# A change to a kernel

A Trainium2 kernel in Tile for eight cores. Each change is traced through the code before it is run; then its result is given, and at the end why.

## The inputs

From the reference program:

~~~python
kernel_name = 'mk_macaron_d1_jaxref_r8_27e66d'
~~~

The reference program's inputs, by name, type and shape, before any split over the cores:

~~~text
L0_attn_x: bfloat16 [8, 256, 256]
L0_attn_w_q: bfloat16 [256, 256]
L0_attn_w_k: bfloat16 [256, 256]
L0_attn_w_v: bfloat16 [256, 256]
L0_attn_w_o: bfloat16 [256, 256]
L0_attn_gate: bfloat16 [1]
L0_attn_memories: bfloat16 [4, 256, 256]
L0_attn_memory_norms: bfloat16 [4, 256]
L0_ffn_w_gate: bfloat16 [256, 64]
L0_ffn_w_shared_up: bfloat16 [256, 128]
L0_ffn_w_shared_down: bfloat16 [64, 256]
L0_ffn_w_up: bfloat16 [64, 256, 64]
L0_ffn_w_down: bfloat16 [64, 32, 256]
~~~

## The kernel

This version passes the check below.

~~~python
import concourse.tile as tile
from concourse import bass, mybir
from concourse.replica_groups import get_cc_xor_peer_info
from contextlib import ExitStack
BF = mybir.dt.bfloat16
F32 = mybir.dt.float32
ACT = mybir.ActivationFunctionType
OP = mybir.AluOpType
AX = mybir.AxisListType
GROUPS = [list(range(8))]
def input_shard_spec():
    return {"L0_attn_x": (("core_a", "core_b", "hbm"), None, None)}
class K:
    def __init__(self, tc, ins, outs):
        self.turn = 0
        self.tc, self.nc, self.outs = tc, tc.nc, outs
        self.ins = {k: v[tuple(slice(None) for _ in v.shape)] for k, v in ins.items()}
    def ps(self, shape, dtype=F32, name="ps", b=None):
        if b is None:
            k, self.turn = self.turn, (self.turn + 1) % 8
        else:
            k = (self.base + b) % 8
        return self.psum.tile(shape, dtype, name=name, tag=f"b{k}")
    def mm(self, out, lhsT, rhs, start, stop=True):
        return self.nc.tensor.matmul(out, lhsT, rhs, start=start, stop=stop, skip_group_check=True)
    def loads(self):
        nc, ins = self.nc, self.ins
        W = self.wp
        self.x0 = W.tile([128, 2, 256], BF, name="x0")
        nc.sync.dma_start(out=self.x0[:], in_=ins["L0_attn_x"].flatten_outer_dims().rearrange("(t p) c -> p t c", p=128))
        self.wg = W.tile([128, 2, 64], BF, name="wg")
        nc.scalar.dma_start(out=self.wg[:], in_=ins["L0_ffn_w_gate"].rearrange("(p j) e -> p j e", j=2))
        self.wut, self.wu, self.wd = [], [], []
        up = ins["L0_ffn_w_up"].rearrange("(a e) (p j) h -> a p e (j h)", a=2, j=4)
        for q in range(8):
            if q % 2 == 0:
                t2 = W.tile([128, 8, 4, 64], BF, name=f"wu{q}")
                for a in range(2):
                    nc.sync.dma_start(out=t2[64 * a:64 * a + 64].rearrange("p e j h -> p e (j h)"), in_=up[a, :, 4 * q:4 * q + 8, :])
            self.wut.append(t2[:, 4 * (q % 2):4 * (q % 2) + 4])
            self.wu.append(W.tile([128, 4, 2, 4, 32], BF, name=f"wr{q}"))
        self.wsu = W.tile([128, 4, 128], BF, name="wsu")
        for a in range(2):
            nc.sync.dma_start(out=self.wsu[64 * a:64 * a + 64], in_=ins["L0_ffn_w_shared_up"].rearrange("(p j) e -> p j e", j=4))
        self.wsd = W.tile([128, 256], BF, name="wsd")
        nc.vector.memset(self.wsd[64:128, :], 0.0)
        nc.sync.dma_start(out=self.wsd[0:64, :], in_=ins["L0_ffn_w_shared_down"])
        down = ins["L0_ffn_w_down"].rearrange("(a q e) h c -> a (e h) q c", a=2, e=4)
        for q in range(2):
            t = W.tile([128, 2, 4, 256], BF, name=f"wd{q}")
            for a in range(2):
                nc.sync.dma_start(out=t[:, a], in_=down[a, :, 4 * q:4 * q + 4, :])
            self.wd.append(t)
        self.wn = {n: W.tile([128, 2, 256], BF, name="n" + n) for n in ("w_q", "w_k", "w_v", "w_o")}
        for n in ("w_q", "w_k", "w_v"):
            self.load_weight(n)
        self.gate = W.tile([128, 1], BF, name="gate")
        nc.sync.dma_start(out=self.gate[:], in_=ins["L0_attn_gate"].unsqueeze(0).to_broadcast([128, 1]))
        self.nrm = W.tile([4, 256], BF, name="nrm")
        nc.sync.dma_start(out=self.nrm[:], in_=ins["L0_attn_memory_norms"])
        self.mem = W.tile([128, 4, 2, 256], BF, name="mem")
    def load_weight(self, n):
        pat = "(p t) c -> p t c" if n == "w_o" else "(t p) c -> p t c"
        self.nc.sync.dma_start(out=self.wn[n][:], in_=self.ins["L0_attn_" + n].rearrange(pat, p=128))
    def load_attention(self):
        self.load_weight("w_o")
        self.nc.sync.dma_start(out=self.mem[:], in_=self.ins["L0_attn_memories"].rearrange("m (t p) e -> p m t e", p=128))
    def relay(self, q):
        eng = self.nc.gpsimd if q in (1, 3, 5, 6, 7) else self.nc.vector
        for v in range(2):
            eng.tensor_copy(out=self.wu[q][:, :, v], in_=self.wut[q][:, :, :, 32 * v:32 * v + 32].rearrange("p e j h -> p j e h"))
    def consts(self):
        nc, C = self.nc, self.cp
        g = nc.gpsimd
        U32 = mybir.dt.uint32
        self.junk = C.tile([128, 512], BF, name="junk")
        nc.vector.memset(self.junk[:].bitcast(U32), 0x3C003C00)
        self.pid = nc.vector.partition_id()
        self.eps = C.tile([128, 1], F32, name="eps")
        nc.vector.memset(self.eps[:], 1e-5)
        self.eps4 = C.tile([128, 1], F32, name="eps4")
        nc.vector.memset(self.eps4[:], 4e-5)
        self.neg1 = C.tile([128, 1], F32, name="neg1")
        nc.vector.memset(self.neg1[:], -1.0)
        one = C.tile([128, 128], F32, name="one")
        g.memset(one[:], 1.0)
        self.ones32 = one
        self.mean32 = C.tile([128, 128], F32, name="mean32")
        nc.vector.memset(self.mean32[:], 1.0 / 256)
        self.id32 = C.tile([128, 128], F32, name="id32")
        g.affine_select(out=self.id32[:], in_=one[:], pattern=[[-1, 128]], compare_op=OP.is_equal, fill=0.0, base=0, channel_multiplier=1)
        tri = C.tile([8, 8], BF, name="tri")
        g.affine_select(out=tri[:], in_=one[0:8, 0:8], pattern=[[1, 8]], compare_op=OP.is_gt, fill=0.0, base=0, channel_multiplier=-1)
        self.id = C.tile([128, 128], BF, name="idb")
        g.tensor_copy(out=self.id[:], in_=self.id32[:])
        self.id2 = C.tile([128, 128], BF, name="id2")
        nc.vector.tensor_scalar_mul(out=self.id2[:], in0=self.id32[:], scalar1=2.0)
        self.um = C.tile([128, 257], BF, name="um")
        g.memset(self.um[:, 128:257], 1.0)
        g.affine_select(out=self.um[:, 0:128], in_=one[:], pattern=[[1, 128]], compare_op=OP.is_gt, fill=0.0, base=0, channel_multiplier=-1)
        self.onesb = self.um[:, 256:257]
        self.tri = tri
        self.wm = C.tile([32, 2, 256], BF, name="wm")
        self.negb = C.tile([128, 128], BF, name="negb")
        nc.vector.memset(self.negb[:], -1.0)
        self.hs = C.tile([128, 256], BF, name="hs")
        nc.vector.memset(self.hs[64:128, :], 0.0)
    def consts2(self):
        nc, C = self.nc, self.cp
        g = nc.gpsimd
        U32 = mybir.dt.uint32
        one = self.ones32
        NEG = -1.0e9
        zero = C.tile([128, 128], BF, name="zero")
        g.memset(zero[:], 0.0)
        self.mqk = C.tile([128, 128], BF, name="mqk")
        self.mkq = C.tile([128, 128], BF, name="mkq")
        g.affine_select(out=self.mqk[:], in_=zero[:], pattern=[[-1, 128]], compare_op=OP.is_ge, fill=NEG, base=0, channel_multiplier=1)
        g.affine_select(out=self.mkq[:], in_=zero[:], pattern=[[1, 128]], compare_op=OP.is_ge, fill=NEG, base=0, channel_multiplier=-1)
        self.aug = C.tile([128, 1], F32, name="aug")
        a4 = C.tile([128, 4], F32, name="a4")
        g.affine_select(out=a4[:], in_=one[:, 0:4], pattern=[[-32, 4]], compare_op=OP.is_equal, fill=0.0, base=-16, channel_multiplier=1)
        self.a4 = a4
        self.wqp = C.tile([128, 2, 16, 32], BF, name="wqp")
        g.memset(self.wqp[:].bitcast(U32), 0)
        self.wkp = C.tile([128, 2, 16, 32], BF, name="wkp")
        g.memset(self.wkp[:].bitcast(U32), 0)
        self.negm = [C.tile([128, n, 4, 32], BF, name=f"negm{k}") for k, n in enumerate((4, 2, 2))]
        for t in self.negm:
            g.memset(t[:].bitcast(U32), 0)
        self.vaug = C.tile([128, 2, 16, 17], BF, name="vaug")
        g.memset(self.vaug[:, :, :, 16], 1.0)
    def bank(self, dtype=F32, name="b", b=None):
        return self.ps([128, 512 if dtype == F32 else 1024], dtype, name=name, b=b)[:]
    def busy(self, p, n):
        for k in range(n):
            self.mm(p, self.id[:], self.junk[:, 0:p.shape[-1]], start=True)
    def warm(self, n):
        p = self.bank(name="wu")
        for k in range(n):
            self.mm(p, self.junk[:, 0:128], self.junk[:], start=(k == 0))
    def attn_weights(self, names, b=None):
        nc, C = self.nc, self.cp
        ps = {}
        for n in names:
            src = self.wn[n]
            q = self.bank(BF, name="wT", b=b)
            p = q[:, 0:512].rearrange("p (j c) -> p j c", j=2)
            for j in range(2):
                for t in range(2):
                    blk = src[:, t, j::2] if n != "w_o" else src[:, t, j * 128:(j + 1) * 128]
                    nc.tensor.transpose(p[:, j, t * 128:(t + 1) * 128], blk, self.id[:])
            if n == "w_v":
                self.nT = C.tile([128, 2, 4], BF, name="nT")
                self.nTs = C.tile([128, 2, 4], BF, name="nTs")
                for t in range(2):
                    nc.tensor.transpose(q[:, 512 + 4 * t:516 + 4 * t], self.nrm[:, t * 128:(t + 1) * 128], self.id[0:4, 0:4])
                norms = q[:, 512:520].rearrange("p (t m) -> p t m", t=2)
            ps[n] = p
        def evacuate():
            for n, p in ps.items():
                if n == "w_q":
                    self.wqT = C.tile([128, 2, 256], BF, name="wqT")
                    nc.scalar.activation(out=self.wqp[:, :, :, 0:16], in_=p.rearrange("p j (h d) -> p j h d", d=16), func=ACT.Copy, scale=0.25)
                    nc.scalar.copy(out=self.wqT[:], in_=p)
                elif n == "w_k":
                    nc.scalar.copy(out=self.wkp[:, :, :, 0:16], in_=p.rearrange("p j (h d) -> p j h d", d=16))
                elif n == "w_v":
                    self.wvT = C.tile([128, 2, 256], BF, name="wvT")
                    nc.scalar.copy(out=self.wvT[:], in_=p)
                    nc.scalar.copy(out=self.nT[:], in_=norms)
                    nc.scalar.activation(out=self.nTs[:], in_=norms, func=ACT.Copy, scale=1.0 / 256)
                else:
                    self.woT = C.tile([128, 2, 256], BF, name="woT")
                    nc.scalar.copy(out=self.woT[:].rearrange("p j (c t) -> p j t c", t=2), in_=p.rearrange("p j (t c) -> p j t c", t=2))
        return evacuate
    def gates(self):
        nc, C = self.nc, self.cp
        self.g = C.tile([128, 2], F32, name="g")
        nc.scalar.activation(out=self.g[:, 0:1], in_=self.gate[:], func=ACT.Exp, scale=-1.0)
        nc.scalar.activation(out=self.g[:, 1:2], in_=self.gate[:], func=ACT.Exp, scale=1.0)
    def finish_gates(self):
        nc = self.nc
        nc.vector.tensor_reduce(out=self.aug[:], in_=self.a4[:], axis=AX.X, op=OP.add)
        nc.vector.tensor_scalar_add(out=self.g[:], in0=self.g[:], scalar1=1.0)
        nc.vector.reciprocal(out=self.g[:], in_=self.g[:])
    def stats(self, x, t):
        nc, S = self.nc, self.sp
        if t == 0:
            self.st = S.tile([128, 2, 6], F32, name="st")
            self.mv = S.tile([128, 2, 2], F32, name="mv")
            self.rs = S.tile([128, 2], F32, name="rs")
        nc.vector.bn_stats(out=self.st[:, t, :], in_=x)
        nc.vector.bn_aggr(out=self.mv[:, t, :], in_=self.st[:, t, :])
    def rstd(self, t, eps=None):
        nc = self.nc
        nc.scalar.activation(out=self.rs[:, t:t + 1], in_=self.mv[:, t, 1:2], func=ACT.Ln, bias=(eps or self.eps)[:])
        nc.scalar.activation(out=self.rs[:, t:t + 1], in_=self.rs[:, t:t + 1], func=ACT.Exp, scale=-0.5)
    def xhat(self, out, x, mv, rs, t):
        self.nc.vector.tensor_scalar(out=out, in0=x, scalar1=mv[:, t, 0:1], scalar2=rs[:, t:t + 1], op0=OP.subtract, op1=OP.mult)
    def raw_transpose(self, x, first):
        nc, S = self.nc, self.sp
        if first:
            p = self.bank(BF, name="xr")
            for t in range(2):
                for j in range(2):
                    nc.tensor.transpose(p[:, 256 * j + 128 * t:256 * j + 128 * t + 128], x[:, t, j::2], self.id[:])
            xr = S.tile([128, 2, 256], BF, name="xr")
            nc.scalar.copy(out=xr[:], in_=p[:, 0:512].rearrange("p (j c) -> p j c", j=2))
            return xr
        xr = S.tile([128, 2, 256], F32, name="xr32")
        ps = [self.bank(name="xr") for t in range(2)]
        for t in range(2):
            for j in range(2):
                nc.tensor.transpose(ps[t][:, 128 * j:128 * j + 128], x[:, t, j::2], self.id32[:])
        for t in range(2):
            nc.scalar.copy(out=xr[:, :, t * 128:(t + 1) * 128], in_=ps[t][:, 0:256].rearrange("p (j c) -> p j c", j=2))
        return xr
    def norm_ffn(self, x):
        nc, S = self.nc, self.sp
        xnb = S.tile([128, 2, 256], BF, name="xnb")
        xT = S.tile([128, 4, 256], BF, name="xT")
        pb = [self.bank(BF, name="xTp") for t in range(2)]
        for t in range(2):
            self.xhat(xnb[:, t], x[t], self.mv, self.rs, t)
            for j in range(4):
                for a in range(2):
                    nc.tensor.transpose(pb[t][64 * a:64 * a + 64, 128 * j:128 * j + 128], xnb[:, t, j::4], self.id[:])
        for t in range(2):
            nc.scalar.copy(out=xT[:, :, t * 128:(t + 1) * 128], in_=pb[t][:, 0:512].rearrange("p (j c) -> p j c", j=4))
        self.nrs = S.tile([128, 2], F32, name="nrs")
        nc.gpsimd.tensor_scalar_mul(out=self.nrs[:], in0=self.rs[:], scalar1=-1.0)
        return xT
    def norm_attn(self, acc, x1):
        nc, S = self.nc, self.sp
        xn = [S.tile([128, 256], BF, name=f"xna{t}") for t in range(2)]
        xT = [S.tile([128, 2, 128], BF, name=f"xTa{t}") for t in range(2)]
        def hat(t):
            self.xhat(xn[t][:], acc[t], self.mv, self.rs, t)
        def half(t):
            nc.vector.tensor_scalar_mul(out=x1[:, t, :], in0=acc[t], scalar1=0.5)
        def transpose(t, p=None):
            p = self.bank(BF, name="xTp", b=7) if p is None else p
            for j in range(2):
                nc.tensor.transpose(p[:, 128 * j:128 * j + 128], xn[t][:, j::2], self.id[:])
            nc.scalar.copy(out=xT[t][:], in_=p[:, 0:256].rearrange("p (j c) -> p j c", j=2))
        return hat, half, transpose, xT
    def logits(self, xr, first, between=None):
        nc, S = self.nc, self.sp
        b = self.bank(name="gate")
        lg = b[:, 0:128].rearrange("p (t e) -> p t e", t=2)
        if first:
            self.ncs = self.cp.tile([128, 64], F32, name="ncs")
            for j in range(2):
                self.mm(b[:, 128:192], self.negb[:], self.wg[:, j, :], start=(j == 0))
        for t in range(2):
            for j in range(2):
                self.mm(lg[:, t, :], xr[:, j, t * 128:(t + 1) * 128] if first else xr[t][:, j, :], (self.wg if first else self.wg32)[:, j, :], start=(not first and t == 0 and j == 0))
        xT = between() if between else None
        if first:
            self.relay(0)
            self.relay(1)
            nc.vector.tensor_copy(out=self.ncs[:], in_=b[:, 128:192])
        z = S.tile([128, 2, 64], F32, name="z")
        for t in range(2):
            nc.vector.scalar_tensor_tensor(out=z[:, t, :], in0=self.ncs[:], scalar=self.mv[:, t, 0:1], in1=lg[:, t, :], op0=OP.mult, op1=OP.add)
        return (xT, z) if between else z
    def open_counts(self, li):
        allc = self.sp.tile([8, 64], BF, name=f"allc{li}")
        stack = ExitStack()
        cc = stack.enter_context(self.tc.collective(replica_groups=GROUPS, shared_outs=[allc[:]], sems=1))
        self.counts = (allc, stack, cc)
    def ffn(self, x, z, xT, li, out_dt, tail):
        nc, S = self.nc, self.sp
        first = li == 0
        allc, stack, cc = self.counts
        nrs = self.nrs
        banks = {}
        h = [S.tile([128, 2, 256], BF, name=f"h{kk}") for kk in range(8)]
        def up(kk, t=None):
            if kk not in banks:
                banks[kk] = [self.bank(name=f"up{a}") for a in range(2)]
            ps, wu = banks[kk], self.wu[kk]
            c0, c1 = (0, 256) if t is None else (128 * t, 128 * t + 128)
            for gv in range(2):
                for j in range(4):
                    for a in range(2):
                        r = slice(64 * a, 64 * a + 64)
                        self.mm(ps[a][:, 256 * gv + c0:256 * gv + c1], wu[r, j, gv].rearrange("p e h -> p (e h)"), xT[r, j, c0:c1], start=(gv == 0 and j == 0 and t != 1), stop=(j == 3))
        def silu(kk, direct=False):
            sg = S.tile([128, 2, 256], BF, name="sg", bufs=3)
            for a in range(2):
                nc.scalar.activation(out=sg[:, a], in_=banks[kk][a][:, 0:256], func=ACT.Silu)
                if direct:
                    nc.vector.tensor_mul(out=h[kk][:, a], in0=sg[:, a], in1=banks[kk][a][:, 256:512])
            if direct:
                return
            vb = S.tile([128, 2, 256], BF, name="vb", bufs=3)
            for a in range(2):
                nc.scalar.copy(out=vb[:, a], in_=banks[kk][a][:, 256:512])
            nc.vector.tensor_mul(out=h[kk][:], in0=sg[:], in1=vb[:])
        if not first:
            self.second()
            up(0, 0)
        s = S.tile([128, 2, 64], F32, name="s")
        top = S.tile([128, 2, 8], F32, name="top")
        mask = S.tile([128, 2, 64], BF, name="mask")
        ws = S.tile([128, 2, 64], F32, name="ws")
        den = S.tile([128, 2], F32, name="den")
        w = S.tile([128, 2, 64], BF, name="w")
        for t in range(2):
            nc.vector.max(out=top[:, t, :], in_=z[:, t, :])
        for t in range(2):
            nc.vector.tensor_scalar(out=mask[:, t, :], in0=z[:, t, :], scalar1=top[:, t, 5:6], scalar2=None, op0=OP.is_ge)
        def count():
            cp = self.bank(name="cp")[0:1, 0:64]
            for t in range(2):
                self.mm(cp, self.onesb, mask[:, t, :], start=(t == 0))
            cnt = S.tile([1, 64], BF, name=f"cnt{li}")
            nc.vector.tensor_copy(out=cnt[:], in_=cp)
            inc = cc.remote_dma_broadcast_einops(allc[:], cnt[:], remote_sem=cc.sems[0], repeat="R p f -> S (R p) f")
            return inc
        if not first:
            inc = count()
            self.keep()
        for t in range(2):
            nc.scalar.activation(out=s[:, t, :], in_=z[:, t, :], func=ACT.Exp, scale=nrs[:, t:t + 1])
        nc.scalar.activation(out=s[:], in_=s[:], func=ACT.Ln, bias=1.0)
        nc.scalar.activation(out=s[:], in_=s[:], func=ACT.Exp, scale=-1.0)
        nc.scalar.preload_act_table_set("silu_and_others")
        up(0, None if first else 1)
        if first:
            inc = count()
        if first:
            self.relay(2)
            self.relay(3)
            self.relay(5)
            self.relay(6)
        up(1)
        for t in range(2):
            nc.vector.scalar_tensor_tensor(out=ws[:, t, :], in0=z[:, t, :], scalar=top[:, t, 5:6], in1=s[:, t, :], op0=OP.is_ge, op1=OP.mult, accum_out=den[:, t:t + 1])
        nc.vector.reciprocal(out=den[:], in_=den[:])
        for t in range(2):
            nc.vector.tensor_scalar_mul(out=w[:, t, :], in0=ws[:, t, :], scalar1=den[:, t:t + 1])
        if first:
            self.relay(4)
        wbs = S.tile([128, 8, 2, 256], BF, name="wbs")
        def capacity():
            cc.wait_inc(cc.sems[0], inc, acquire=[allc[:]])
            stack.close()
            if tail is not None:
                tail(None, None)
            for a in range(2):
                self.mm(self.pp[0:32, 256 * a:256 * a + 256], allc[:, 32 * a:32 * a + 32], self.ind[:].to_broadcast([8, 256]), start=False)
            wm = self.wm
            nc.vector.scalar_tensor_tensor(out=wm[:].rearrange("e a c -> e (a c)"), in0=self.pp[0:32, :], scalar=128.0, in1=self.pws[:], op0=OP.is_lt, op1=OP.mult)
            for kk in range(8):
                (nc.gpsimd if kk in (1, 4, 7) else nc.sync).dma_start(out=wbs[:, kk].rearrange("p a c -> p (a c)"), in_=wm[4 * kk:4 * kk + 4].rearrange("e a c -> e (a c)").unsqueeze(1).to_broadcast([4, 32, 512]))
            if first:
                self.load_attention()
                self.consts2()
        def keep_weights():
            self.pws = S.tile([32, 512], F32, name="pws")
            nc.scalar.copy(out=self.pws[:], in_=self.pw[0:32, :])
        def position():
            self.pp, self.pw = pp, pw = [self.bank(name=n) for n in ("pp", "pw")]
            for a in range(2):
                e, c = slice(32 * a, 32 * a + 32), 256 * a
                self.mm(pp[0:32, c:c + 256], mask[:, 0, e], self.um[:, 0:256], start=(a == 0), stop=False)
                self.mm(pp[0:32, c + 128:c + 256], mask[:, 1, e], self.um[:, 0:128], start=False, stop=False)
                for t in range(2):
                    self.mm(pw[0:32, c + 128 * t:c + 128 * t + 128], w[:, t, e], self.id[:], start=(a == 0 and t == 0))
        if not first:
            position()
            silu(0, True)
            keep_weights()
            capacity()
        up(2)
        if first:
            silu(0, True)
        if first:
            position()
        silu(1, True)
        if first:
            keep_weights()
        up(3)
        if first:
            self.relay(7)
            self.wg32 = self.cp.tile([128, 2, 64], F32, name="wg32")
            nc.gpsimd.tensor_copy(out=self.wg32[:], in_=self.wg[:])
            self.ind = self.cp.tile([8, 1], BF, name="ind")
            nc.vector.tensor_copy(out=self.ind[:], in_=self.tri[:, bass.ds(self.pid, 1)])
        silu(2, True)
        if first:
            capacity()
        up(4)
        def weigh(kk):
            (nc.gpsimd if not first and kk in (0, 2, 4) else nc.vector).tensor_mul(out=h[kk][:], in0=h[kk][:], in1=wbs[:, kk])
        silu(3, True)
        up(5)
        silu(4, True)
        up(6)
        weigh(0)
        silu(5)
        up(7)
        weigh(1)
        silu(6)
        weigh(2)
        self.base = self.turn
        sh = [self.bank(name=f"sh{a}") for a in range(2)]
        for j in range(4):
            for a in range(2):
                r = slice(64 * a, 64 * a + 64)
                self.mm(sh[a][0:64, 0:256], self.wsu[r, j, 64 * a:64 * a + 64], xT[r, j, :], start=(j == 0), stop=(j == 3))
        weigh(3)
        silu(7)
        if first:
            evacuate = self.attn_weights(["w_k", "w_q", "w_v"])
        acc = [self.bank(name=f"acc{t}")[:, 0:256] for t in range(2)]
        sgs = S.tile([64, 256], BF, name="sgs")
        nc.scalar.activation(out=sgs[:], in_=sh[1][0:64, 0:256], func=ACT.Silu)
        nc.scalar.preload_act_table_set("natural_log_exp_and_others")
        if first:
            self.gates()
            evacuate()
        for kk in (4, 5, 6):
            weigh(kk)
        nc.vector.tensor_mul(out=self.hs[0:64, :], in0=sgs[:], in1=sh[0][0:64, 0:256])
        weigh(7)
        if first:
            for t in range(2):
                self.mm(acc[t], self.id2[:], x[:, t, :], start=True, stop=False)
        def down(kk, t):
            for m in range(2):
                self.mm(acc[t], h[kk][:, m, t * 128:(t + 1) * 128], self.wd[kk // 4][:, m, kk % 4, :], start=(not first and kk == 0 and m == 0), stop=(kk == 7 and m == 1))
        y = S.tile([128, 2, 256], out_dt, name=f"y{li}")
        for t in range(2):
            for kk in range(8):
                down(kk, t)
                if kk == 6:
                    self.mm(acc[t], self.hs[:, t * 128:(t + 1) * 128], self.wsd[:], start=False, stop=False)
                if t == 1 and kk == 6 and first:
                    norm[2](0)
            if first:
                if t == 0:
                    pre = [self.ps([128, 4, 128], name="sc", b=k) for k in (0, 1, 4)]
                    blocks = self.mqk[:].unsqueeze(1).to_broadcast([128, 4, 128])
                    nc.vector.tensor_copy(out=pre[0][:], in_=blocks)
                if t == 1:
                    self.attn_weights(["w_o"], 5)()
                self.stats(acc[t], t)
                self.rstd(t, self.eps4)
                if t == 0:
                    self.finish_gates()
                    norm = self.norm_attn(acc, y)
                    norm[0](0)
                    norm[1](0)
                    for p in pre[1:]:
                        nc.scalar.copy(out=p[:], in_=blocks)
            else:
                nc.vector.scalar_tensor_tensor(out=y[:, t, :], in0=acc[t], scalar=0.5, in1=x[:, t, :], op0=OP.mult, op1=OP.add)
                tail(y, t)
        if first:
            return self.attention(norm, y, pre)
        return acc, y
    def attention(self, norm, x1, pre):
        nc, S = self.nc, self.sp
        hat, half, transpose, xT = norm
        ROWS = [slice(32 * j, 32 * j + 32) for j in range(4)]
        B2, B3, B4, B5, B6, B0, B1, B7 = range(8)
        q = [S.tile([128, 4, 128], BF, name=f"q{t}") for t in range(2)]
        k = [S.tile([128, 4, 128], BF, name=f"k{t}") for t in range(2)]
        qa = [S.tile([128, n, 128], BF, name=f"qa{c}") for c, n in enumerate((4, 2, 2))]
        pr = [[S.tile([128, 4, 128], BF, name=f"pr{c}{j}") for j in range(4)] for c in range(3)]
        loc = [S.tile([128, 16, 16], BF, name=f"loc{t}") for t in range(2)]
        sb, eb = {}, {}
        def project(w, t, b):
            p = self.ps([128, 4, 128], name="pj", b=b)
            for i in range(4):
                for j in range(2):
                    self.mm(p[:, i, :], w[:, j, 4 * i:4 * i + 4, :].rearrange("p a b -> p (a b)"), xT[t][:, j, :], start=(i == 0 and j == 0))
            return p
        def take(o, p, vector=False):
            if vector:
                nc.vector.tensor_scalar_add(out=o, in0=p, scalar1=self.aug[:])
            else:
                nc.scalar.activation(out=o, in_=p, func=ACT.Identity, bias=self.aug[:])
        def mask(into, c, j, b, m):
            p = self.ps([128, 4, 128], name="sc", b=b)
            into[c, j] = p
            o = p[:] if c == 0 else p[:, 1::2, :]
            n = 4 if c == 0 else 2
            self.mm(o, self.id[:], m[:].unsqueeze(1).to_broadcast([128, n, 128]), start=True, stop=False)
        def s_score(c, js):
            if c == 0:
                for i in range(4):
                    for j in js:
                        r = ROWS[j]
                        self.mm(sb[c, j][:, i, :], q[0][r, i, :], k[0][r, i, :], start=False)
                return
            for i in range(2):
                for kt in range(2):
                    for j in js:
                        r, e = ROWS[j], 2 * (c - 1) + i
                        self.mm(sb[c, j][:, 2 * i + kt, :], q[1][r, e, :], k[kt][r, e, :], start=False)
        def rowmax(c, js):
            for j in js:
                p = sb[c, j][:] if c == 0 else sb[c, j][:].rearrange("p (i a) b -> p i (a b)", i=2)
                nc.vector.tensor_reduce(out=self.negm[c][:, :, j, 16], in_=p, axis=AX.X, op=OP.max, negate=True)
        def fold(c, b):
            n = 4 if c == 0 else 2
            shared = not isinstance(b, int)
            p = b if shared else self.ps([128, n, 128], name="qa", b=b)
            self.mm(p[:, 0:n, :], self.id[:], q[0][:] if c == 0 else q[1][:, 2 * c - 2:2 * c, :], start=True, stop=False)
            for i in range(n):
                self.mm(p[:, i, :], self.negm[c][:, i].rearrange("p a b -> p (a b)"), self.id[:], start=False)
            return lambda: nc.scalar.copy(out=qa[c][:], in_=p[:, 0:n, :])
        def e_score(c, js, banks=None):
            if banks:
                for j, b in zip(js, banks):
                    eb[c, j] = self.ps([128, 4, 128], name="sc", b=b)
            for i in range(4 if c == 0 else 2):
                for kt in range(1 if c == 0 else 2):
                    for j in js:
                        r = ROWS[j]
                        self.mm(eb[c, j][:, i if c == 0 else 2 * i + kt, :], k[kt][r, i if c == 0 else 2 * (c - 1) + i, :], qa[c][r, i, :], start=(c < 2 and i == 0 and kt == 0))
        def exps(c, js):
            for j in js:
                nc.scalar.activation(out=pr[c][j][:], in_=eb[c, j][:], func=ACT.Exp)
        def affine(c):
            for j in range(4):
                blk = pr[c][j][:] if c == 0 else pr[c][j][:, 1::2, :]
                nc.gpsimd.affine_select(out=blk, in_=blk, pattern=[[0, 4 if c == 0 else 2], [1, 128]], compare_op=OP.is_ge, fill=0.0, base=0, channel_multiplier=-1)
        def values(c, av, start, js=range(4)):
            n = 4 if c == 0 else 2
            for j in js:
                for i in range(n):
                    h = 4 * (i if c == 0 else 2 * (c - 1) + i) + j
                    for kt in range(1 if c == 0 else 2):
                        self.mm(av[:, h, :], pr[c][j][:, i if c == 0 else 2 * i + kt, :], self.vaug[:, kt, h, :], start=(start and j == 0 and i == 0 and kt == 0))
        def divide(t, av, hs):
            rs = S.tile([128, 16], F32, name=f"rsum{t}")
            n = hs.stop - hs.start
            nc.vector.reciprocal(out=rs[:, hs], in_=av[:, hs, 16])
            nc.vector.tensor_mul(out=loc[t][:, hs, :], in0=av[:, hs, 0:16], in1=rs[:, hs].unsqueeze(2).to_broadcast([128, n, 16]))
        for j in range(3):
            sb[0, j] = pre[j]
        pk = project(self.wkp, 0, B5)
        take(k[0][:], pk[:], True)
        pq = project(self.wqp, 0, B4)
        hat(1)
        take(q[0][:], pq[:])
        half(1)
        mask(sb, 0, 3, B0, self.mqk)
        vp = self.ps([128, 2, 256], name="vpp", b=B5)
        def v_project(t):
            for j in range(2):
                self.mm(vp[:, t, :], xT[t][:, j, :], self.wvT[:, j, :], start=(t == 0 and j == 0))
        xhl = [[S.tile([128, 256], BF, name=f"xhl{t}{k}") for k in range(2)] for t in range(2)]
        xr = [S.tile([128, 2, 2, 128], BF, name=f"xr{t}") for t in range(2)]
        def parts(t):
            nc.gpsimd.tensor_copy(out=xhl[t][0][:], in_=x1[:, t, :])
            nc.gpsimd.tensor_sub(out=xhl[t][1][:], in0=x1[:, t, :], in1=xhl[t][0][:])
        def turn(t, p):
            for m in range(2):
                for j in range(2):
                    nc.tensor.transpose(p[:, m, j, :], xhl[t][m][:, j::2], self.id[:])
        for t in range(2):
            parts(t)
        both = self.bank(BF, name="both", b=B7)
        xp = both[:, 256:768].rearrange("p (m j c) -> p m j c", m=2, j=2)
        turn(0, xp)
        v_project(0)
        transpose(1, both)
        nc.scalar.copy(out=xr[0][:], in_=xp)
        qf = self.ps([128, 2, 256], name="qf", b=B1)
        nc.vector.memset(qf[:], 1.0)
        s_score(0, range(4))
        pk = project(self.wkp, 1, B4)
        take(k[1][:], pk[:])
        pq = project(self.wqp, 1, B7)
        take(q[1][:], pq[:])
        rowmax(0, range(4))
        for t in range(2):
            for m in range(2):
                for j in range(2):
                    self.mm(qf[:, m, t * 128:(t + 1) * 128], self.wqT[:, j, m * 128:(m + 1) * 128], xT[t][:, j, :], start=False)
        sig = S.tile([128, 2, 256], BF, name="sig")
        sums = S.tile([128, 2], F32, name="sums")
        em = S.tile([128, 2, 256], F32, name="em")
        nc.scalar.activation(out=em[:], in_=qf[:], func=ACT.Exp, bias=self.neg1[:])
        for d in range(2):
            nc.vector.scalar_tensor_tensor(out=sig[:, d, :], in0=em[:, d, :], scalar=1.0, in1=qf[:, d, :], op0=OP.min, op1=OP.max, accum_out=sums[:, d:d + 1])
        shl = [S.tile([128, 2], BF, name=f"shl{m}") for m in range(2)]
        nc.gpsimd.tensor_copy(out=shl[0][:], in_=sums[:])
        nc.gpsimd.tensor_sub(out=shl[1][:], in0=sums[:], in1=shl[0][:])
        v_project(1)
        nc.scalar.activation(out=self.vaug[:, :, :, 0:16], in_=vp[:].rearrange("p t (h d) -> p t h d", d=16), func=ACT.Copy, scale=self.g[:, 1:2])
        SB = [B4, B2, B3, B7]
        for j in range(4):
            mask(sb, 1, j, SB[j], self.mqk)
        s_score(1, range(4))
        fold(0, B6)()
        rowmax(1, [0, 1])
        rec = S.tile([128, 8], F32, name="rec")
        mx = S.tile([128, 1], F32, name="mx")
        we = S.tile([128, 4], F32, name="we")
        wsum = S.tile([128, 1], F32, name="wsum")
        coef = S.tile([128, 2, 4], BF, name="coef")
        wogs = [S.tile([128, 2, 64], BF, name=f"wog{m}") for m in range(2)]
        p = self.ps([128, 4, 128], name="sc", b=B0)
        eb[0, 2] = p
        self.busy(p[:].rearrange("p a b -> p (a b)"), 2)
        for j, b in ((0, B6), (1, B1), (3, B5)):
            eb[0, j] = self.ps([128, 4, 128], name="sc", b=b)
        e_score(0, range(4))
        rp = self.bank(name="rp", b=B4)
        rl = rp[:, 64:68]
        for t in range(2):
            for d in range(2):
                self.mm(rp[:, 4 * t:4 * t + 4], sig[:, d, t * 128:(t + 1) * 128], self.nT[:, d, :], start=(t == 0 and d == 0))
        for m in range(2):
            for d in range(2):
                self.mm(rl, shl[m][:, d:d + 1].to_broadcast([128, 128]), self.nTs[:, d, :], start=False)
        exps(0, [0, 1])
        rowmax(1, [2])
        nc.vector.tensor_reduce(out=mx[:], in_=rl, axis=AX.X, op=OP.max, negate=True)
        nc.vector.tensor_scalar_max(out=rec[:], in0=rp[:, 0:8], scalar1=1e-6)
        exps(0, [2])
        nc.scalar.activation(out=we[:], in_=rl, func=ACT.Exp, bias=mx[:], accum_out=wsum[:])
        rowmax(1, [3])
        SB = [B2, B3, B4, B7]
        p = self.ps([128, 4, 128], name="sc", b=B2)
        sb[2, 0] = p
        self.busy(p[:].rearrange("p a b -> p (a b)"), 1)
        self.mm(p[:, 1::2, :], self.id[:], self.mqk[:].unsqueeze(1).to_broadcast([128, 2, 128]), start=True, stop=False)
        mask(sb, 2, 1, B3, self.mqk)
        s_score(2, (0, 1))
        fold(1, B6)()
        exps(0, [3])
        affine(0)
        for j in (2, 3):
            mask(sb, 2, j, SB[j], self.mqk)
        s_score(2, (2, 3))
        rowmax(2, [0])
        nc.vector.reciprocal(out=rec[:], in_=rec[:])
        nc.vector.reciprocal(out=wsum[:], in_=wsum[:])
        rowmax(2, [1])
        nc.vector.tensor_scalar(out=we[:], in0=we[:], scalar1=wsum[:], scalar2=self.g[:, 0:1], op0=OP.mult, op1=OP.mult)
        rowmax(2, [2])
        nc.vector.tensor_mul(out=coef[:], in0=rec[:].rearrange("p (t m) -> p t m", t=2), in1=we[:].unsqueeze(1).to_broadcast([128, 2, 4]))
        rowmax(2, [3])
        EB = [B1, B0, B6, B5]
        e_score(1, (0, 1), EB[0:2])
        e_score(1, (2, 3), EB[2:4])
        exps(1, range(4))
        affine(1)
        self.open_counts(1)
        self.every = [S.tile([128, 7, 256], BF, name=f"every{t}") for t in range(2)]
        for e in self.every:
            nc.gpsimd.memset(e[:].bitcast(mybir.dt.uint32), 0)
        av0f = self.bank(name="av0", b=B2)
        av0 = av0f[:, 0:272].rearrange("p (h d) -> p h d", d=17)
        values(0, av0, True)
        wog = av0f[:, 384:512].rearrange("p (d e) -> p d e", d=2)
        for d in range(2):
            for t in range(2):
                self.mm(wog[:, d, :], self.wn["w_o"][:, t, d * 128:(d + 1) * 128], self.wg[:, t, :], start=False)
        cpn = []
        for t in range(2):
            p = self.ps([128, 4, 128], name="cpn", b=(B3, B4)[t])
            for m in range(4):
                self.mm(p[:, m, :], coef[:, t, m:m + 1].to_broadcast([128, 128]), self.id[:], start=(m == 0))
            cpn.append(p)
        fold(2, B7)()
        for j in range(4):
            mask(eb, 2, j, EB[j], self.mkq)
        e_score(2, range(4))
        cb = [S.tile([128, 4, 128], BF, name=f"cb{t}") for t in range(2)]
        sgc = [S.tile([128, 2, 4, 128], BF, name=f"sgc{t}") for t in range(2)]
        nc.vector.tensor_copy(out=cb[0][:], in_=cpn[0][:])
        nc.scalar.copy(out=cb[1][:], in_=cpn[1][:])
        exps(2, range(4))
        av1f = self.bank(name="av1", b=B3)
        av1 = av1f[:, 0:272].rearrange("p (h d) -> p h d", d=17)
        comb = [self.ps([128, 2, 128], name=f"comb{t}", b=(B7, B2)[t]) for t in range(2)]
        cT = [S.tile([128, 2, 128], BF, name=f"cT{t}") for t in range(2)]
        ops = [self.bank(name="op", b=(B4, EB[2])[t]) for t in range(2)]
        def spread(t):
            for d in range(2):
                nc.vector.tensor_mul(out=sgc[t][:, d], in0=cb[t][:], in1=sig[:, d:d + 1, t * 128:(t + 1) * 128].to_broadcast([128, 4, 128]))
        def residual(t):
            for m in range(2):
                self.mm(ops[t][:, 0:256], self.id[:], xhl[t][m][:], start=(m == 0), stop=False)
        def memory(t, dts=range(2)):
            for dt in dts:
                for m in range(4):
                    for d in range(2):
                        self.mm(comb[t][:, dt, :], self.mem[:, m, d, dt * 128:(dt + 1) * 128], sgc[t][:, d, m, :], start=(dt == 0 and m == 0 and d == 0), stop=False)
        def locT(t, dt):
            self.mm(comb[t][:, dt, :], loc[t][:, 8 * dt:8 * dt + 8, :].rearrange("p a b -> p (a b)"), self.id[:], start=False)
        def plain_logits(t):
            for m in range(2):
                for j in range(2):
                    self.mm(lg[:, t, :], xr[t][:, m, j, :], self.wg[:, j, :], start=(t == 0 and m == 0 and j == 0), stop=False)
        def output(t):
            for dt in range(2):
                self.mm(ops[t][:, 0:256], cT[t][:, dt, :], self.woT[:, dt, :], start=False, stop=(dt == 1))
        def output_logits(t):
            for m in range(2):
                for dt in range(2):
                    self.mm(lg[:, t, :], cT[t][:, dt, :], wogs[m][:, dt, :], start=False)
        spread(0)
        divide(0, av0, slice(0, 16))
        spread(1)
        memory(0)
        values(1, av1, True)
        locT(0, 0)
        locT(0, 1)
        nc.vector.tensor_copy(out=wogs[0][:], in_=wog)
        nc.vector.tensor_sub(out=wogs[1][:], in0=wog, in1=wogs[0][:])
        divide(1, av1, slice(0, 8))
        nc.vector.tensor_copy(out=cT[0][:], in_=comb[0][:])
        xp = self.bank(BF, name="xp", b=EB[0])[:, 0:512].rearrange("p (m j c) -> p m j c", m=2, j=2)
        turn(1, xp)
        nc.scalar.copy(out=xr[1][:], in_=xp)
        memory(1, (0,))
        values(2, av1, False)
        divide(1, av1, slice(8, 16))
        memory(1, (1,))
        locT(1, 0)
        residual(0)
        residual(1)
        locT(1, 1)
        output(0)
        nc.scalar.copy(out=cT[1][:], in_=comb[1][:])
        self.stats(ops[0][:, 0:256], 0)
        self.rstd(0)
        lgf = self.bank(name="lg", b=EB[1])
        lg = lgf[:, 0:128].rearrange("p (t e) -> p t e", t=2)
        output(1)
        plain_logits(0)
        plain_logits(1)
        output_logits(0)
        output_logits(1)
        idle = self.bank(name="idle", b=B7)
        xn = [S.tile([128, 256], BF, name=f"xnb{t}") for t in range(2)]
        xT = S.tile([128, 4, 256], BF, name="xT")
        z = S.tile([128, 2, 64], F32, name="z")
        x2 = S.tile([128, 2, 256], F32, name="x2")
        self.nrs = S.tile([128, 2], F32, name="nrs")
        def norm(t):
            self.xhat(xn[t][:], ops[t][:, 0:256], self.mv, self.rs, t)
            p = self.bank(BF, name="xTp", b=(B3, EB[3])[t])
            for j in range(4):
                for a in range(2):
                    nc.tensor.transpose(p[64 * a:64 * a + 64, 128 * j:128 * j + 128], xn[t][:, j::4], self.id[:])
            nc.scalar.copy(out=xT[:, :, t * 128:(t + 1) * 128], in_=p[:, 0:512].rearrange("p (j c) -> p j c", j=4))
        def gate(t):
            nc.vector.scalar_tensor_tensor(out=z[:, t, :], in0=self.ncs[:], scalar=self.mv[:, t, 0:1], in1=lg[:, t, :], op0=OP.mult, op1=OP.add)
        self.stats(ops[1][:, 0:256], 1)
        self.rstd(1)
        norm(0)
        gate(0)
        self.busy(idle, 2)
        def second():
            norm(1)
            gate(1)
            nc.gpsimd.tensor_scalar_mul(out=self.nrs[:], in0=self.rs[:], scalar1=-1.0)
        self.second = second
        def keep():
            for t in range(2):
                nc.vector.tensor_copy(out=x2[:, t, :], in_=ops[t][:, 0:256])
        self.keep = keep
        self.turn = (self.base + B1) % 8
        return x2, xT, z
    def tail(self, y, t):
        nc = self.nc
        if y is None:
            self.tail_stack = ExitStack()
            self.cc = self.tail_stack.enter_context(self.tc.collective(replica_groups=GROUPS, shared_outs=[e[:] for e in self.every], sems=2))
            return
        every, cc = self.every[t], self.cc
        def peer(arm, core, bit):
            return get_cc_xor_peer_info(core, bit, node_id_4=arm.node_id_4)
        for arm in self.tc.SwitchCoreId([mybir.EngineType.Pool], n=128):
            rank = arm.logical % 8
            if rank:
                p = peer(arm, arm.logical, rank)
                cc.remote_dma(every[:, rank - 1, :], y[:, t, :], remote_sem=cc.sems[t], pid=p.peer_pid, routing_id=p.peer_routing_id, dma_engine_mask=p.peer_dma_mask)
            else:
                if t == 0:
                    cc.wait_entry_barrier(synchronizes=[every[:]])
                total = sum(bin(peer(arm, arm.logical + r, r).peer_dma_mask).count("1") for r in range(1, 8))
                cc.wait_inc(cc.sems[t], total, acquire=[every[:]])
        out = self.outs[0][:, :, :].rearrange("r (t p) c -> p r t c", p=128)
        nc.sync.dma_start(out=out[:, 0, t, :], in_=y[:, t, :])
        nc.scalar.dma_start(out=out[:, 1:5, t, :], in_=every[:, 0:4, :])
        nc.sync.dma_start(out=out[:, 5:8, t, :], in_=every[:, 4:7, :])
        if t == 1:
            self.tail_stack.close()
    def body(self):
        nc = self.nc
        nc.scalar.preload_act_table_set("natural_log_exp_and_others")
        self.open_counts(0)
        self.loads()
        self.consts()
        with self.tc.psum_pool(name="ps", bufs=1) as self.psum:
            self.warm(4)
            for t in range(2):
                self.stats(self.x0[:, t, :], t)
                self.rstd(t)
            xr = self.raw_transpose(self.x0, True)
            self.warm(2)
            xT = self.norm_ffn([self.x0[:, t, :] for t in range(2)])
            z = self.logits(xr, True)
            x2, xT, z = self.ffn(self.x0, z, xT, 0, F32, None)
            self.ffn(x2, z, xT, 1, BF, self.tail)
    def run(self):
        tc, nc = self.tc, self.nc
        with tc.sbuf_pool(name="w", bufs=1) as self.wp, tc.sbuf_pool(name="c", bufs=1) as self.cp, \
                tc.sbuf_pool(name="s", bufs=1) as self.sp:
            with tc.manual_schedule():
                self.body()
def kernel(tc, ins, outs):
    K(tc, ins, outs).run()
~~~

## The check

Each version is built for the chip and then run in the instruction-level simulator with its race detector on. The run must end, and the outputs must be finite and agree with the reference within bounds. A version can fail by a data race, a semaphore race, a deadlock, NaN or inf, wrong values, a read of memory that it has not written, or a refusal by the build. The simulator fills memory that was never written with NaN and refuses most reads of bytes that still belong to an earlier tile. Tile gives a tile its slot at its first write; tiles of one tag take their slots in the order in which the code first writes them, while other ready work may be reordered; a deadlock over slots is found when the kernel is built. The race detector takes semaphore waits and drains, with what follows from them, as order. Queue order serves between TensorE's matmuls and transposes, except in the row-tile case below; on another engine it does not order a compute instruction's write after an earlier compute instruction's read, whatever the distance. It also counts as data races, when nothing orders them, two engines on one PSUM bank and 32-partition quadrant, reads included; two matmuls from different row tiles of one tiling mode into one bank and quadrant; and two Pool instructions in which different Q7 cores both read or both write the same 16 partitions, the cores being counted from each operand's start partition. A wait on an engine's compute instruction covers its earlier compute instructions. Most reads of SBUF or PSUM bytes last written under another tensor's name are refused, padding included.

## Change 1, to the kernel above

~~~diff
--- before.py
+++ after.py
@@ -690,8 +690,7 @@
             for d in range(2):
                 nc.vector.tensor_mul(out=sgc[t][:, d], in0=cb[t][:], in1=sig[:, d:d + 1, t * 128:(t + 1) * 128].to_broadcast([128, 4, 128]))
         def residual(t):
-            for m in range(2):
-                self.mm(ops[t][:, 0:256], self.id[:], xhl[t][m][:], start=(m == 0), stop=False)
+            nc.scalar.copy(out=ops[t][:, 0:256], in_=x1[:, t, :])
         def memory(t, dts=range(2)):
             for dt in dts:
                 for m in range(4):
@@ -713,45 +712,45 @@
         spread(0)
         divide(0, av0, slice(0, 16))
         spread(1)
+        residual(0)
+        residual(1)
         memory(0)
         values(1, av1, True)
         locT(0, 0)
         locT(0, 1)
         nc.vector.tensor_copy(out=wogs[0][:], in_=wog)
-        nc.vector.tensor_sub(out=wogs[1][:], in0=wog, in1=wogs[0][:])
         divide(1, av1, slice(0, 8))
         nc.vector.tensor_copy(out=cT[0][:], in_=comb[0][:])
+        memory(1, (0,))
+        values(2, av1, False)
+        divide(1, av1, slice(8, 16))
+        nc.vector.tensor_sub(out=wogs[1][:], in0=wog, in1=wogs[0][:])
+        memory(1, (1,))
+        output(0)
+        locT(1, 0)
+        locT(1, 1)
+        self.stats(ops[0][:, 0:256], 0)
+        self.rstd(0)
+        nc.scalar.copy(out=cT[1][:], in_=comb[1][:])
         xp = self.bank(BF, name="xp", b=EB[0])[:, 0:512].rearrange("p (m j c) -> p m j c", m=2, j=2)
         turn(1, xp)
         nc.scalar.copy(out=xr[1][:], in_=xp)
-        memory(1, (0,))
-        values(2, av1, False)
-        divide(1, av1, slice(8, 16))
-        memory(1, (1,))
-        locT(1, 0)
-        residual(0)
-        residual(1)
-        locT(1, 1)
-        output(0)
-        nc.scalar.copy(out=cT[1][:], in_=comb[1][:])
-        self.stats(ops[0][:, 0:256], 0)
-        self.rstd(0)
         lgf = self.bank(name="lg", b=EB[1])
         lg = lgf[:, 0:128].rearrange("p (t e) -> p t e", t=2)
         output(1)
         plain_logits(0)
-        plain_logits(1)
         output_logits(0)
-        output_logits(1)
         idle = self.bank(name="idle", b=B7)
         xn = [S.tile([128, 256], BF, name=f"xnb{t}") for t in range(2)]
         xT = S.tile([128, 4, 256], BF, name="xT")
         z = S.tile([128, 2, 64], F32, name="z")
         x2 = S.tile([128, 2, 256], F32, name="x2")
         self.nrs = S.tile([128, 2], F32, name="nrs")
+        xTp = {}
+        def hat2(t):
+            self.xhat(xn[t][:], ops[t][:, 0:256], self.mv, self.rs, t)
         def norm(t):
-            self.xhat(xn[t][:], ops[t][:, 0:256], self.mv, self.rs, t)
-            p = self.bank(BF, name="xTp", b=(B3, EB[3])[t])
+            p = xTp[t] = self.bank(BF, name="xTp", b=(B3, EB[3])[t])
             for j in range(4):
                 for a in range(2):
                     nc.tensor.transpose(p[64 * a:64 * a + 64, 128 * j:128 * j + 128], xn[t][:, j::4], self.id[:])
@@ -760,9 +759,13 @@
             nc.vector.scalar_tensor_tensor(out=z[:, t, :], in0=self.ncs[:], scalar=self.mv[:, t, 0:1], in1=lg[:, t, :], op0=OP.mult, op1=OP.add)
         self.stats(ops[1][:, 0:256], 1)
         self.rstd(1)
+        hat2(0)
+        hat2(1)
         norm(0)
+        plain_logits(1)
+        output_logits(1)
         gate(0)
-        self.busy(idle, 2)
+        self.busy(idle, 1)
         def second():
             norm(1)
             gate(1)
~~~

### Trace

1. The diff, in order.
   - `residual(t)`: two identity matmuls become `nc.scalar.copy` of float32 `x1` into `ops[t][:, 0:256]`, and both calls move ahead of `memory(0)`.
   - The `wogs[1]` subtraction, which reads `wog`, moves below `memory(1, (0,))`, `values(2, av1, False)` and the second `divide(1, ...)`.
   - `output(0)`, `stats` and `rstd(0)` move up. `cT[1]`, `xp` and `turn(1)` move down.
   - `plain_logits(1)` and `output_logits(1)` move after `norm(0)`.
   - `hat2` is split out of `norm`, `xTp` records the bank tile, and `busy(idle, 2)` becomes 1.

2. The banks. `B2, B3, B4, B5, B6, B0, B1, B7 = range(8)` gives B2=0, B3=1, B4=2, B5=3, B6=4, B0=5, B1=6, B7=7, each offset by `self.base`. `EB = [B1, B0, B6, B5]`. So `ops` sits in B4 and B6, `comb` in B7 and B2, `xp` in B1, and `lg` in B0. Every tag has one slot, because the pool has `bufs=1`.

3. Does `output(t)`, with `start=False`, add to the ScalarE seed? The Trainium skill's PSUM page says ScalarE writes leave the written-bits alone, so the earlier tenants decide.
   - B4 held `cpn[1]`. Its m=0 matmul starts the bank, and m=1, 2, 3 fill columns 128 to 511 on 128 partitions, so all bits are set.
   - B6 held `eb[2, 2]`. The mask matmul with `start=True` sets blocks 1 and 3. Then `e_score(2)`, whose start is false for c=2, writes blocks 2i+kt = 0, 1, 2, 3, so all bits are set.
   - The first `output` matmul in columns 0 to 255 therefore adds. The seed is a float32 write to PSUM, legal on ScalarE, and `x1` is complete from `half(0)` and `half(1)`.

4. Are the slots for `ops` free that early? `cb[1]` copies `cpn[1]` out, and `exps(2, range(4))` reads `eb[2, 2]`. Both stand above `residual` in the code and on the same ScalarE queue, so the releases precede the new first writes.

5. Does the moved `wogs[1]` read still see its tile? `wog = av0f[:, 384:512]`, and `av0f = self.bank(name="av0", b=B2)`. The next tile of that tag is `comb[1]`, since `(B7, B2)[1]` is B2. Its first write is the first matmul of `memory(1, (0,))`, with dt=0, m=0, d=0. Before the change every reader of `av0f` (`divide(0, ...)`, the `wogs[0]` copy and the subtraction) stood above that write. Now the subtraction stands below it. `comb[1]` cannot take slot B2 until all accessors of `av0f` are finished, so this TensorE matmul needs the later VectorE subtraction.

6. Can VectorE reach the subtraction first? Following the two queues in written order:
   - TensorE: `memory(0)`, `values(1, ...)`, `locT(0, 0)`, `locT(0, 1)`, `memory(1, (0,))`, `values(2, av1, False)`.
   - VectorE: `wogs[0]` copy, `divide(1, ..., slice(0, 8))`, `cT[0]` copy, `divide(1, ..., slice(8, 16))`, `wogs[1]` subtraction.
   - The second `divide` reads heads 8 to 15 of `av1`. For c=2, `values` writes h = 4*(2+i)+j, so i=0, j=0 gives 8, i=0, j=3 gives 11, and i=1, j=3 gives 15. It therefore needs `values(2, ...)`, which is queued behind `memory(1, (0,))`.
   The cycle is `memory(1, (0,))` → subtraction → second `divide` → `values(2)` → `memory(1, (0,))`.

7. Could reordering break the cycle? The subtraction's own inputs, `wog` and `wogs[0]`, are ready early, so a free scheduler could hoist it. But `run` wraps the body in `with tc.manual_schedule():`, whose name and the hand-placed order point to instructions kept as written. Under that order the slot cannot be freed. This is the one uncertain point.

8. The remaining places.
   - `xp` in B1 follows `exps(2)`, and its read precedes any further use of B1.
   - `norm(0)` takes B3 after both divides of `av1`.
   - `idle` takes B7 after the `cT[0]` copy.
   - In `lg`, only t=0, m=0, j=0 starts the bank. The t=1 columns 64 to 127 then have clear bits, so `plain_logits(1)` overwrites first and adds afterwards.
   - `hat2(1)` follows `rstd(1)`, and `second()` still transposes `xn[1]` afterwards.

9. Forecast. The ScalarE seed closes on the bits set by `cpn[1]` and `e_score(2)`. The delayed `wog` read does not close: it holds bank B2 against `comb[1]` in a cycle between TensorE and VectorE, met on every run in written order. A deadlock over the slot, found at build, is expected.

Verdict before the run: it deadlocks (chance of passing: 14 in 100).

### Result

The version deadlocked.

~~~text
concourse.bass_interp.DeadlockException: Deadlock detected!
Tile comb1_1038 (needed by I-1091, InstMatmult from kernel.py::25) is waiting for a slot of tag 'b1' of pool 'ps' (bufs=1); all of that tag's slots are held by av0_966.
If the tiles on a line above must be live at the same time, raise bufs= for their tag or give some of them another tag.
Core 0, ins I-1092, InstMatmult from kernel.py::25 deadlocked waiting for instruction I-1091, InstMatmult from kernel.py::25 to start in instruction I-1092
Core 0, ins I-1093, InstMatmult from kernel.py::25 deadlocked waiting for instruction I-1092, InstMatmult from kernel.py::25 to start in instruction I-1093
Core 0, ins I-1101, InstMatmult from kernel.py::25 deadlocked waiting for instruction I-1100, InstMatmult from concourse/kernels/
~~~

## Trying a fix

Steps 5 and 6 found this fault: `comb1_1038` waits at I-1091 for the one slot of tag 'b1', held by `av0_966`. The repair must put the last `wog` read before `memory(1, (0,))` and the second `divide`; after the `cT[0]` copy it still stands later than before.

~~~diff
--- before.py
+++ after.py
@@ -722,8 +722,8 @@
         divide(1, av1, slice(0, 8))
         nc.vector.tensor_copy(out=cT[0][:], in_=comb[0][:])
+        nc.vector.tensor_sub(out=wogs[1][:], in0=wog, in1=wogs[0][:])
         memory(1, (0,))
         values(2, av1, False)
         divide(1, av1, slice(8, 16))
-        nc.vector.tensor_sub(out=wogs[1][:], in0=wog, in1=wogs[0][:])
         memory(1, (1,))
         output(0)
~~~

The subtraction then needs only `wog` and `wogs[0]`, both produced earlier, so `av0` is released before `comb[1]` is first written, and no edge leads back from `values(2)`. The moved line adds no tile and no write. The remaining risk is what the deadlock hid: the ScalarE seed of `ops` on written-bits left by `cpn[1]` and `e_score(2)`, and the later reuse of the banks. Both close when followed through the code, so a pass is likely. Chance of passing: 88 in 100.

The patched version passed the check.

The run confirms that the cycle over the slot is gone and that the hidden risks, the ScalarE seed among them, pass the check; the patched version was not run on a chip. The patch cures the fault for the check and gives up part of the subtraction's delay. "The repair must put" is too strong: the code also leaves room for `comb[1]` in `EB[0]`, free after `exps(2, range(4))`, with `xp` in B2.

## Why change 1 failed

The rule, from the message and the check's text, is that a tile takes its tag's slot at its first write, and only after the holder has been released. With `bufs=1` each bank has one slot. In the passing kernel the subtraction stood above `memory(1, (0,))` and above the second `divide`, so the last reader of `av0f` waited for nothing queued behind the first write of `comb[1]`.

On a chip. The build stops while the instructions are being ordered, so no program exists and nothing reaches a chip.

The trace in hindsight. The forecast was right. Steps 5 and 6 decided it, and both hold. The head numbers recount as 8, 11 and 15, and tag 'b1' fits B2=0 with a base of 1.

Step 7 inferred from the name `manual_schedule` and the hand-placed order that the written order holds; the deadlock bears that out. Step 3's seed is sound on the page, and the patched version keeps it. No second fault showed.

To carry over. When a read of a PSUM tile is moved later under a hand-kept order with one slot per tag, find the next tile of that tag and its first write. Then check that neither the moved read nor anything ahead of it on its engine depends on work queued behind that write.
